# A change to a kernel

A Trainium2 kernel in raw Bass. Each change is traced through the code before it is run; then its result is given, and at the end why.

## The inputs

From the reference program:

~~~python
kernel_name = 'mk_adj_preln_d4_adj_r2_356be4'
~~~

The reference program's inputs, by name, type and shape:

~~~text
x: float32 [2048, 512]
adj: float32 [2048, 2048]
L0_gnn_W_seq: float32 [512, 512]
L0_gnn_a1: float32 [32]
L0_gnn_a2: float32 [32]
L0_gnn_W_out: float32 [512, 512]
L0_gnn_b_out: float32 [512]
L1_gnn_W: float32 [8, 512, 64]
L1_gnn_a1: float32 [8, 64]
L1_gnn_a2: float32 [8, 64]
L1_gnn_W1: float32 [256, 512]
L1_gnn_b1: float32 [256]
L1_gnn_W2: float32 [128, 256]
L1_gnn_b2: float32 [128]
L1_gnn_W3: float32 [256, 128]
L1_gnn_b3: float32 [256]
L1_gnn_W4: float32 [512, 256]
L1_gnn_b4: float32 [512]
L2_gnn_adj_scaling_factor: float32 []
L2_gnn_weight: float32 [512, 512]
L2_gnn_wgt_alpha: float32 []
L2_gnn_act_alpha: float32 []
L2_gnn_act_alpha2: float32 []
~~~

## The kernel

This version passes the check below. Parts that the changes do not touch are left out, as marked.

~~~python
from contextlib import ExitStack, contextmanager
import numpy as np
import concourse.bass as bass
from concourse import mybir
ALU = mybir.AluOpType
ACT = mybir.ActivationFunctionType
AXX = mybir.AxisListType.X
dt = mybir.dt
F32, F16, BF16, U8, I8, I32, FP8 = dt.float32, dt.float16, dt.bfloat16, dt.uint8, dt.int8, dt.int32, dt.float8e4
ds = bass.ds
P = 128
N, D = 2048, 512
NT = N // P
KT = D // P
CH = 4
NC = NT // CH
CW = CH * P
BANK = 512
MAGIC = 1.5 * 2.0 ** 23
EDGE = 64.0
VSCALE = 16.0
LO = 2048.0
EPS = 1e-5
# ... lines 24 to 30 left out
class Ring:
    def __init__(self, sem, depth):
        self.sem, self.depth = sem, depth
    def fill(self, eng):
        eng.sem_inc(self.sem, self.depth)
    def free(self, eng, t):
        eng.wait_ge(self.sem, t + 1)
    def over(self, eng, t):
        eng.wait_ge(self.sem, t + 1 + self.depth)
class Chain:
    def __init__(self, eng, sem, start=0):
        self.eng, self.sem, self.count = eng, sem, start
    def __call__(self, ins):
        ins.then_inc(self.sem, 1)
        self.count = self.count + 1
        self.eng.wait_ge(self.sem, self.count)
# ... lines 47 to 51 left out
def scope(nc, ctx):
    def sb(name, shape, dtype):
        return ctx.enter_context(nc.sbuf_tensor(name, shape, dtype))
    def pb(name, shape, dtype=F32):
        return ctx.enter_context(nc.psum_tensor(name, shape, dtype))
    def sem(name):
        SEMS.append(nc.alloc_semaphore(name))
# ... lines 59 to 196 stand in the diff
        act.wait_ge(s_var, 1)
        act.activation(k.sd[:], k.rv[:], ACT.Sqrt).then_inc(s_sd, 1)
        return
    dve.tensor_scalar(k.rv[:], k.mv[:, :, 1], EPS, None, ALU.add).then_inc(s_var, 1)
# ... lines 201 to 204 left out
def newton(dve, did, r, v, tmp):
    did(dve.tensor_tensor(tmp, r, r, ALU.mult))
    did(dve.tensor_tensor(tmp, tmp, v, ALU.mult))
    did(dve.tensor_scalar(tmp, tmp, -0.5, 1.5, ALU.mult, ALU.add))
    did(dve.tensor_tensor(r, r, tmp, ALU.mult))
LN_STEPS = 6
def project(nc, k, i):
    H = k.heads[i]
    with ExitStack() as ctx:
        sb, pb, sem = scope(nc, ctx)
        w = sb(f"pw{i}", [P, KT, D], F32)
        h = [sb(f"ph{i}_{s}", [P, D], F32) for s in range(2)]
        hT = [sb(f"phT{i}_{s}", [P, KT, CW], F32) for s in range(2)]
        hs = sb(f"phs{i}", [P, NC, KT], F32)
        hb = sb(f"phb{i}", [P, KT, P], F32)
        psT = [pb(f"ppsT{i}_{s}", [P, KT, P]) for s in range(2)]
        psV = [pb(f"ppsV{i}_{s}", [P, D]) for s in range(2)]
        psR = [pb(f"ppsR{i}_{s}", [P, CW]) for s in range(2)]
        w_in, s_var, s_sd, s_ln = (sem(f"p{n}{i}") for n in ("w_in", "var", "sd", "ln"))
        h_ready, v_ready, r_ready, m_ready = (sem(f"p{n}{i}") for n in ("h_ready", "v_ready", "r_ready", "m_ready"))
# ... lines 225 to 270 stand in the diff
            ln_finish(k, act, None, s_var, s_sd)
            act.wait_ge(s_ln, LN_STEPS)
            def norm_to(t, b):
# ... lines 274 to 276 left out
                act.activation(h[b][:], k.X[:, ds(t, 1), :].rearrange("p t n -> p (t n)"), ACT.Relu,
                               bias=k.nmr[:, ds(t, 1)], scale=k.rstd[:, ds(t, 1)]).then_inc(h_ready, 1)
            def values(t, b):
                act.wait_ge(v_ready, t + 1)
                act.activation(k.V[:, ds(t, 1), :].rearrange("p t n -> p (t n)"), psV[b][:], ACT.Copy).then_inc(v_taken.sem, 1)
            def degrees(t, s):
                act.wait_ge(s8_diag, t + 1)
                if not (isinstance(t, int) and t == 0):
                    act.wait_ge(deg_moved, t)
                passed(act, act_passed)
                act.activation(junk[:], S8[s][:].bitcast(FP8), ACT.Copy, accum_out=dsum[:]).then_inc(s8_deg, 1)
                act.wait_ge(s8_deg, t + 1)
                passed(act, act_passed)
                act.activation(k.deg[:, ds(t, 1)], dsum[:], ACT.Copy).then_inc(deg_moved, 1)
            def chunk(c):
                for s in range(CH):
# ... lines 293 to 328 stand in the diff
                for s in range(CH):
                    t = 4 * c + s
                    dve.wait_ge(t_done, t + 1)
# ... lines 332 to 380 stand in the diff
            def turn(c, s):
                t = 4 * c + s
                pe.wait_ge(h_ready, t + 1)
                hT_taken.free(pe, t)
                for f in range(KT):
                    last = pe.transpose(psT[s % 2][:, f, :], h[s % 2][:, f * P:(f + 1) * P], k.ident[:])
                last.then_inc(t_done, 1)
            def values(c, s, b):
                t = 4 * c + s
                hT_taken.over(pe, t)
                v_taken.free(pe, t)
                for f in range(KT):
                    last = pe.matmul(psV[s % 2][:], hT[b][:, f, s * P:(s + 1) * P], w[:, f, :], start=(f == 0), stop=(f == KT - 1))
                last.then_inc(v_ready, 1)
            for c in range(NC):
                b = c % 2
                turn(c, 0)
                for s in range(CH):
                    if s + 1 < CH:
# ... lines 400 to 417 stand in the diff
        sb, pb, sem = scope(nc, ctx)
        f4 = sb(f"f4_{i}", [P, N], F32)
        f2 = sb(f"f2_{i}", [64, N], F32)
        t0 = sb(f"ft_{i}", [H, N], F32)
        t1 = sb(f"fu_{i}", [H, N], F32)
        t2 = sb(f"fv_{i}", [H, N], F32)
# ... lines 424 to 429 stand in the diff
        def _(sp):
            sp.dma_start(k.a_dram[0:H, :], k.arow[0:H, :]).then_inc(s_o, 16)
            sp.wait_ge(s_o, 16)
        @block.gpsimd
        def _(pool):
            pool.memset(f4[:], 0.0).then_inc(s_z, 1)
            pool.memset(f2[:], 0.0).then_inc(s_z, 1)
        @block.vector
        def _(dve):
# ... lines 439 to 442 left out
            did(dve.tensor_scalar(t0[:], k.arow[0:H, :], mx[:, 0:1], 1.0 - SLOPE, ALU.add, ALU.mult))
            did(dve.tensor_scalar(t1[:], t0[:], 0.0, None, ALU.min))
            did(dve.tensor_scalar(t2[:], t0[:], -1.0, 0.0, ALU.mult, ALU.min))
# ... lines 446 to 451 stand in the diff
                dve.wait_ge(s_t, 2)
                dve.tensor_copy(k.rc[:, q, :, 0:H], ps4[:, :, 32 * q:32 * q + H])
                dve.tensor_scalar(k.cc[:, q, :, 0:H], ps4[:, :, 64 + 32 * q:64 + 32 * q + H], VSCALE, None, ALU.mult)
        @block.scalar
        def _(act):
            act.wait_ge(s_z, 1)
            act.wait_ge(s_d, 3)
            act.activation(f4[64:64 + H, :], k.brow[0:H, :], ACT.Exp, bias=mx[:, 1:2]).then_inc(s_e, 1)
            act.activation(f4[96:96 + H, :], k.brow[0:H, :], ACT.Exp, bias=mx[:, 2:3], scale=SLOPE).then_inc(s_e, 1)
            act.wait_ge(s_d, 6)
            act.activation(f4[0:H, :], t1[:], ACT.Exp).then_inc(s_e, 1)
            act.activation(f4[32:32 + H, :], t2[:], ACT.Exp).then_inc(s_e, 1)
        @block.tensor
        def _(pe):
            pe.wait_ge(s_b, 2)
# ... lines 467 to 472 stand in the diff
            last.then_inc(s_t, 1)
def attend(nc, k, i):
    H = k.heads[i]
# ... lines 476 to 484 left out
    with ExitStack() as ctx:
        sb, pb, sem = scope(nc, ctx)
# ... lines 487 to 490 left out
        S = 3 if len(cg) < G else 2
# ... lines 492 to 506 left out
        block = ctx.enter_context(nc.Block())
        def started(n, lag=0):
            return not isinstance(n, int) or n >= lag
        def running(n, lag=0):
# ... lines 511 to 711 left out
        sb, pb, sem = scope(nc, ctx)
        w = sb("wout", [P, KT, D], F32)
        bias = sb("bout", [P, D], F32)
# ... lines 715 to 718 left out
        psT = [pb(f"o_psT{s}", [P, KT, P]) for s in range(2)]
        psO = [pb(f"o_psO{s}", [P, D]) for s in range(2)]
        w_in, x_in, x_out = sem("o_w_in"), sem("o_x_in"), sem("o_x_out")
# ... lines 722 to 725 left out
        block = ctx.enter_context(nc.Block())
# ... lines 727 to 738 left out
            def tile(c, s, first):
                t = 4 * c + s
                if not (first and s < 2):
                    pool.wait_ge(t_done, t - 1)
                pool.tensor_copy(o[s % 2][:], k.V[:, ds(t, 1), :].rearrange("p t n -> p (t n)")).then_inc(o_copied, 1)
# ... lines 744 to 751 left out
            def turn(c, s):
                t = 4 * c + s
                pe.wait_ge(o_copied, t + 1)
                oT_taken.free(pe, t)
                for f in range(KT):
                    last = pe.transpose(psT[s % 2][:, f, :], o[s % 2][:, f * P:(f + 1) * P], k.ident[:])
                last.then_inc(t_done, 1)
# ... lines 759 to 768 left out
            def chunk(c):
                turn(c, 0)
                for s in range(CH):
                    if s + 1 < CH:
                        turn(c, s + 1)
                    product(c, s)
# ... lines 775 to 821 left out
def aggregate(dve, k, st_made):
    dve.wait_ge(st_made, NT)
    for t in range(NT):
        dve.bn_aggr(k.mv[:, t, :], k.bn6[:, t, :])
def finish1(nc, k):
    with ExitStack() as ctx:
        sb, pb, sem = scope(nc, ctx)
        w1 = sb("w1", [P, 4, 256], F32)
        w2 = sb("w2", [P, 2, P], F32)
# ... lines 831 to 834 left out
        st = [sb(f"m_st{s}", [P, D], F32) for s in range(2)]
# ... lines 836 to 842 left out
        psT = [pb(f"m_psT{s}", [P, KT, P]) for s in range(2)]
        psM = [pb(f"m_psM{s}", [P, CW]) for s in range(2)]
        psO = [pb(f"m_psO{s}", [P, D]) for s in range(CH)]
        w_in, x_in, st_made, x_made = sem("m_w_in"), sem("m_x_in"), sem("m_stats"), sem("m_x")
        steps, e_made, en_made, t_done = sem("m_steps"), sem("m_exp"), sem("m_enc"), sem("m_turned")
        layer, relu, p_done, z_made = sem("m_layer"), sem("m_relu"), sem("m_product"), sem("m_z")
        eT_made, at8_in = sem("m_eT_made"), sem("m_at8_in")
        block = ctx.enter_context(nc.Block())
# ... lines 851 to 970 left out
def support(nc, k):
    AHEAD = 2
    with ExitStack() as ctx:
        sb, pb, sem = scope(nc, ctx)
# ... lines 975 to 978 left out
        psT = [pb(f"q_psT{s}", [P, KT, 2 * P], BF16) for s in range(2)]
# ... lines 980 to 984 left out
        block = ctx.enter_context(nc.Block())
# ... lines 986 to 990 left out
        def exists(t):
            return not isinstance(t, int) or t < NT
        def before(t, lag):
            return not isinstance(t, int) or t >= lag
# ... lines 995 to 1012 left out
            def quantise(t, s):
                a = y[s % 2][:]
                did = Chain(dve, y_steps, 2 * t)
                dve.wait_ge(y_made, t + 1)
                did(dve.tensor_scalar(a, a, sc[:, 11:12], 1.0, ALU.mult, ALU.min))
                did(dve.tensor_scalar(a, a, 15.0, MAGIC, ALU.mult, ALU.add))
                dve.tensor_scalar(k.Q[:, ds(t, 1), :].rearrange("p t n -> p (t n)"), a, -MAGIC, None, ALU.add).then_inc(q_made, 1)
# ... lines 1020 to 1034 left out
            def chunk(c):
                for s in range(CH):
                    t = CH * c + s
                    pool.wait_ge(h_capped, t + 1)
                    passed(pool, pool_passed)
                    pool.tensor_scalar(h[s][:], h[s][:], 15.0, MAGIC, ALU.mult, ALU.add).then_inc(h_rounded, 1)
# ... lines 1041 to 1045 left out
            def norm(t, s):
                if before(t, CH):
                    act.wait_ge(x_ready, t - (CH - 1))
                    passed(act, act_passed)
                act.activation(h[s][:], k.X[:, ds(t, 1), :].rearrange("p t n -> p (t n)"), ACT.Relu,
                               bias=k.nmr[:, ds(t, 1)], scale=k.rstd[:, ds(t, 1)]).then_inc(h_ready, 1)
# ... lines 1052 to 1075 left out
        def _(pe):
# ... lines 1077 to 1083 left out
            def chunk(c):
# ... lines 1085 to 1098 left out
def propagate(nc, k):
    with ExitStack() as ctx:
        sb, pb, sem = scope(nc, ctx)
        S8 = sb("S8", [P, NT, N], U8)
# ... lines 1103 to 1106 left out
        dinv, dt_, dm, fac = (sb(f"l_{n}", [P, NT], F32) for n in ("dinv", "dtmp", "dzs", "dys"))
        zero_if = sb("l_guard", [P, NT], F32)
        ps = pb("l_ps", [P, 8, BANK])
        a_in = [sem(f"l_a_in{q}") for q in range(4)]
        names = ("deg_steps", "col", "prod", "stats", "ln", "sd", "z", "zhi", "zlo", "taken")
# ... lines 1112 to 1118 stand in the diff
                sp.dma_start(S8[:, 4 * q:4 * q + 4, :], k.s8_dram[q * CW:(q + 1) * CW, :].rearrange("(t p) n -> p t n", p=P)).then_inc(a_in[q], 16)
            with sp.Fori(0, NT) as t:
                sp.wait_ge(taken, 2 * NT + t + 1)
                sp.dma_start(k.out[ds(P * t, P), :], k.X[:, ds(t, 1), :].rearrange("p t n -> p (t n)")).then_inc(s_out, 16)
            sp.wait_ge(s_out, 16 * NT)
# ... lines 1124 to 1126 left out
        def _(pool):
            def columns(r, t, s, src, first):
                if not (first and s < 2):
                    pool.wait_ge(p_done, NT * r + t - 1)
                pool.tensor_copy(col[s % 2][:].bitcast(I32), src[:].bitcast(I32)[:, :, ds(t * 32, 32)]).then_inc(c_made, 1)
# ... lines 1132 to 1188 left out
        def _(dve):
# ... lines 1190 to 1192 left out
            dve.wait_ge(root, 1)
# ... lines 1194 to 1202 left out
            def residual(t):
                dve.wait_ge(p_done, t + 1)
                dve.scalar_tensor_tensor(k.X[:, t, :], ps[:, t % 8, :], k.scal[:, 7:8], k.X[:, t, :], ALU.mult, ALU.add).then_inc(taken, 1)
# ... lines 1206 to 1225 stand in the diff
                    dve.wait_ge(z_hi, t + 1)
                    dve.tensor_tensor(Z[:, t, 1, :], zf[t % CH][:], Z[:, t, 0, :], ALU.subtract).then_inc(z_lo, 1)
            for c in range(NC):
# ... lines 1229 to 1234 left out
            with every(dve, 0, NT, 2) as t:
                for s in range(2):
                    dve.wait_ge(p_done, NT + t + (s + 1))
                    dve.tensor_scalar(zf[s][:], ps[:, 4 * s, :], fac[:, ds(t + s, 1)], None, ALU.mult).then_inc(taken, 1)
                    dve.wait_ge(z_hi, NT + t + (s + 1))
                    dve.tensor_tensor(Y[:, ds(t + s, 1), 1, :].rearrange("p t n -> p (t n)"), zf[s][:],
                                      Y[:, ds(t + s, 1), 0, :].rearrange("p t n -> p (t n)"), ALU.subtract).then_inc(z_lo, 1)
# ... lines 1242 to 1250 left out
def program(nc, args, out):
    SEMS.clear()
    k = Kept()
    k.x, k.adj, k.w = args["x"], args["adj"], [args["W0"], args["W1"]]
# ... lines 1255 to 1258 left out
    k.s_adj, k.s_wgt, k.s_act, k.s_act2, k.w2 = args["s_adj"], args["s_wgt"], args["s_act"], args["s_act2"], args["w2"]
    k.out = out
    k.heads = (16, 8)
# ... lines 1262 to 1266 left out
    k.a8_dram = nc.dram_tensor("a8_dram", [N, N], U8, kind="Internal").ap()
    k.at8_dram = nc.dram_tensor("at8_dram", [P, NT, N], U8, kind="Internal").ap()
    k.s8_dram = nc.dram_tensor("s8_dram", [N, N], U8, kind="Internal").ap()
    k.x1_dram = nc.dram_tensor("x1_dram", [N, D], F32, kind="Internal").ap()
    k.a_dram = nc.dram_tensor("a_dram", [HM, N], F32, kind="Internal").ap()
    with ExitStack() as ctx:
        sb, pb, sem = scope(nc, ctx)
# ... lines 1274 to 1280 stand in the diff
        k.wq = sb("wq", [P, KT, D], BF16)
        k.wab = sb("wab", [P, 2, KT, 64], F32)
        k.scal = sb("scal", [P, 12], F32)
        k.bn6 = sb("bn6", [P, NT, 6], F32)
        k.mv = sb("mv", [P, NT, 2], F32)
        k.rv, k.sd, k.rstd, k.nmr = (sb(n, [P, NT], F32) for n in ("rv", "sd", "rstd", "nmr"))
        k.meanV = sb("meanV", [P, D], F32)
# ... lines 1288 to 1290 left out
        k.V = sb("V", [P, NT, D], F32)
        for i in range(2):
            with ExitStack() as rows:
                sr = scope(nc, rows)[0]
                k.X = sr(f"X_{i}", [P, NT, D], F32)
                k.arow, k.brow = sr(f"arow{i}", [HM, N], F32), sr(f"brow{i}", [HM, N], F32)
                if i == 0:
# ... lines 1298 to 1304 stand in the diff
        k.X = sb("X_2", [P, NT, D], F32)
        finish1(nc, k)
# ... lines 1307 to 1334 left out
~~~

## The check

Each version is built for the chip and then run in the instruction-level simulator with its race detector on. The run must end, and the outputs must be finite and agree with the reference within bounds. A version can fail by a data race, a semaphore race, a deadlock, NaN or inf, wrong values, a read of memory that it has not written, or a refusal by the build. The simulator fills memory that was never written with NaN and refuses most reads of bytes that still belong to an earlier tile.

## Change 1, to the kernel above

~~~diff
--- before.py
+++ after.py
@@ -59,138 +59,223 @@
         return SEMS[-1]
     return sb, pb, sem
 def prepare(nc, k):
+    H = k.heads[0]
     with ExitStack() as ctx:
         sb, pb, sem = scope(nc, ctx)
-        stage = [sb(f"stage{s}", [P, N], F32) for s in range(4)]
+        stage = [sb(f"stage{s}", [P, N], F32) for s in range(CH)]
+        ab = [sb(f"ab{s}", [P, N], BF16) for s in range(2)]
         a8 = [sb(f"a8_{s}", [P, N], U8) for s in range(2)]
-        wl = [sb(f"wl{i}", [P, KT, D], F32) for i in range(2)]
-        av = sb("av", [P, 4, D], F32)
-        prod = [sb(f"prod{b}", [P, KT, D], F32) for b in range(2)]
-        onesb = sb("onesb", [P, P], BF16)
-        adj_ps = pb("adj_ps", [P, 8, BANK])
-        adj_in = [sem(f"adj_in{s}") for s in range(4)]
+        w = sb("w0", [P, KT, D], F32)
+        av = sb("av0", [P, 2, D], F32)
+        prod = [k.V[:, NT - KT * (j + 1):NT - KT * j, :] for j in range(2)]
+        h = [sb(f"h0_{s}", [P, D], F32) for s in range(2)]
+        hT = [sb(f"hT0_{s}", [P, KT, P], F32) for s in range(2)]
+        ps_a = pb("adj_ps", [P, 2, NT, P], BF16)
+        psT = pb("h_ps", [P, KT, P])
+        psV = [pb(f"v_ps{s}", [P, D]) for s in range(2)]
+        psR = pb("r_ps", [P, 2, P])
+        adj_in = [sem(f"adj_in{s}") for s in range(CH)]
         a8_out = [sem(f"a8_out{s}") for s in range(2)]
-        ready, setup = sem("consts_ready"), sem("consts_setup")
-        wl_in, sc_in, x_in, x_stat = sem("wl_in"), sem("sc_in"), sem("x_in"), sem("x_stat")
-        turned, made, cnt, emp = sem("adj_turned"), sem("a8_made"), sem("edges_counted"), sem("empty_made")
-        multiplied, folded = sem("w_multiplied"), sem("w_folded")
-        cleared = sem("wab_cleared")
-        taken = Ring(sem("adj_taken"), 2)
+        x_in = [sem(f"x_in{c}") for c in range(NC)]
+        consts, setup, cleared, wl_in, sc_in = (sem(f"s_{n}") for n in ("consts", "setup", "cleared", "wl_in", "sc_in"))
+        ab_made, a_turned, a_taken, a8_made = (sem(f"s_{n}") for n in ("ab_made", "adj_turned", "adj_taken", "a8_made"))
+        multiplied, folded = sem("s_multiplied"), sem("s_folded")
+        stats, stats_in, ln, sd_made = (sem(f"s_{n}") for n in ("stats", "stats_in", "ln", "sd"))
+        h_made, h_turned, hT_made, v_done, v_taken, r_done, r_taken = (
+            sem(f"s_{n}") for n in ("h", "h_turned", "hT", "v_done", "v_taken", "r_done", "r_taken"))
+        k.at8_out = sem("at8_out")
         block = ctx.enter_context(nc.Block())
         @block.sync
         def _(sp):
-            def tiles(c):
-                for s in range(CH):
-                    sp.wait_ge(turned, 4 * c + (s - 3))
-                    sp.wait_ge(made, 4 * c + (s - 3))
-                    sp.dma_start(stage[s][:], k.adj[ds(512 * c + 128 * s, P), :]).then_inc(adj_in[s], 16)
-            for s in range(4):
+            def tokens(c):
+                sp.dma_start(k.X[:, CH * c:CH * c + CH, :], k.x[CW * c:CW * c + CW, :].rearrange("(t p) n -> p t n", p=P)).then_inc(x_in[c], 16)
+            tokens(0)
+            sp.dma_start(w[:], k.w[0].rearrange("(k p) n -> p k n", p=P)).then_inc(wl_in, 16)
+            for j in range(2):
+                sp.dma_start(av[:, j, :], k.a[0][j].unsqueeze(0).to_broadcast([P, D])).then_inc(wl_in, 16)
+            for s in range(CH):
                 sp.dma_start(stage[s][:], k.adj[s * P:(s + 1) * P, :]).then_inc(adj_in[s], 16)
-            for i in range(2):
-                for j in range(2):
-                    sp.dma_start(av[:, 2 * i + j, :], k.a[i][j].unsqueeze(0).to_broadcast([P, D])).then_inc(wl_in, 16)
-            tiles(1)
-            sp.dma_start(wl[0][:], k.w[0].rearrange("(k p) n -> p k n", p=P)).then_inc(wl_in, 16)
-            sp.dma_start(wl[1][:], k.w[1].rearrange("(k p) n -> p k n", p=P)).then_inc(wl_in, 16)
-            sp.dma_start(k.X[:], k.x.rearrange("(t p) n -> p t n", p=P)).then_inc(x_in, 16)
+                if s:
+                    tokens(s)
             for i, ap in enumerate((k.s_adj, k.s_wgt, k.s_act, k.s_act2)):
                 sp.dma_start(k.scal[:, i:i + 1], ap.unsqueeze(0).to_broadcast([P, 1])).then_inc(sc_in, 16)
-            with sp.Fori(2, NC) as c:
-                tiles(c)
+            with sp.Fori(1, NC) as c:
+                for s in range(CH):
+                    sp.wait_ge(ab_made, 4 * c + (s - 3))
+                    sp.wait_ge(a8_made, 4 * c + (s - 3))
+                    sp.dma_start(stage[s][:], k.adj[ds(512 * c + 128 * s, P), :]).then_inc(adj_in[s], 16)
+            sp.wait_ge(sc_in, 64)
         @block.gpsimd
         def _(pool):
             pool.memset(k.ident[:], 0.0).then_inc(setup, 1)
             pool.memset(k.identb[:], 0.0).then_inc(setup, 1)
-            pool.memset(k.ones[:], 1.0).then_inc(ready, 1)
-            pool.memset(onesb[:], 1.0).then_inc(ready, 1)
+            pool.memset(k.ones[:], 1.0).then_inc(consts, 1)
             pool.wait_ge(setup, 2)
             for m in (k.ident, k.identb):
                 pool.affine_select(out=m[:], in_=m[:], compare_op=ALU.not_equal, fill=1.0, base=0,
-                                   pattern=[[-1, P]], channel_multiplier=1).then_inc(ready, 1)
+                                   pattern=[[-1, P]], channel_multiplier=1).then_inc(consts, 1)
+            pool.wait_ge(wl_in, 48)
+            pool.tensor_tensor(prod[1], w[:], av[:, 1, :].unsqueeze(1).to_broadcast([P, KT, D]), ALU.mult).then_inc(multiplied, 1)
             for c in range(NC):
                 for s in range(CH):
-                    pool.wait_ge(made, 4 * c + (s + 1))
-                    pool.dma_start(k.a8_dram[512 * c + 128 * s:512 * c + 128 * s + P, :], a8[s % 2][:]).then_inc(a8_out[s % 2], 16)
-                for v in ((), (0,), (1,), (2, 3))[c]:
-                    if v == 0:
-                        pool.wait_ge(wl_in, 96)
-                    if v >= 2:
-                        pool.wait_ge(folded, KT * (v - 1))
-                    pool.tensor_tensor(prod[v % 2][:], wl[v // 2][:], av[:, v, :].unsqueeze(1).to_broadcast([P, KT, D]),
-                                       ALU.mult).then_inc(multiplied, 1)
+                    pool.wait_ge(a8_made, CH * c + s + 1)
+                    pool.dma_start(k.a8_dram[CW * c + P * s:CW * c + P * (s + 1), :], a8[s % 2][:]).then_inc(a8_out[s % 2], 16)
+                pool.wait_ge(a_taken, CH * c + CH)
+                pool.dma_start(k.at8_dram[:, :, CW * c:CW * (c + 1)], k.AT8[:, :, CW * c:CW * (c + 1)]).then_inc(k.at8_out, 16)
             for s in range(2):
                 pool.wait_ge(a8_out[s], 16 * NT // 2)
-            pool.wait_ge(sc_in, 64)
+        @block.vector
+        def _(dve):
+            def statistics(t):
+                dve.wait_ge(x_in[t // CH], 16)
+                dve.bn_stats(k.bn6[:, t, :], k.X[:, t, :]).then_inc(stats, 1)
+            def for_pe(t):
+                dve.wait_ge(adj_in[t % CH], 16 * (t // CH) + 16)
+                if t >= 2:
+                    dve.wait_ge(a_turned, t - 1)
+                dve.tensor_copy(ab[t % 2][:], stage[t % CH][:]).then_inc(ab_made, 1)
+            def transposed(t):
+                dve.wait_ge(a_turned, t + 1)
+                dve.tensor_scalar(k.AT8[:, :, P * t:P * (t + 1)], ps_a[:, t % 2], EDGE, None, ALU.mult).then_inc(a_taken, 1)
+            def h_transposed(t):
+                dve.wait_ge(h_turned, t + 1)
+                if t >= 2:
+                    dve.wait_ge(r_done, t - 1)
+                dve.tensor_copy(hT[t % 2][:], psT[:]).then_inc(hT_made, 1)
+            def rows(t):
+                dve.wait_ge(r_done, t + 1)
+                dve.tensor_copy(k.arow[0:H, P * t:P * (t + 1)], psR[0:H, t % 2, :])
+                dve.tensor_copy(k.brow[0:H, P * t:P * (t + 1)], psR[32:32 + H, t % 2, :]).then_inc(r_taken, 1)
+            def norm(c):
+                chunk_norm(dve, k, c, stats, stats_in, Chain(dve, ln, CHUNK_LN * c), sd_made)
+            dve.memset(k.wab[:], 0.0).then_inc(cleared, 1)
+            for t in range(CH):
+                statistics(t)
+            norm(0)
+            dve.wait_ge(wl_in, 48)
+            dve.tensor_tensor(prod[0], w[:], av[:, 0, :].unsqueeze(1).to_broadcast([P, KT, D]), ALU.mult).then_inc(folded, 1)
+            h_transposed(0)
+            dve.wait_ge(folded, 1)
+            dve.wait_ge(cleared, 1)
+            fold(dve, k, 0, 0, prod[0]).then_inc(folded, 1)
+            for_pe(0)
+            dve.wait_ge(multiplied, 1)
+            fold(dve, k, 0, 1, prod[1]).then_inc(folded, 1)
+            for t in range(NT):
+                if t + 1 < NT:
+                    h_transposed(t + 1)
+                    for_pe(t + 1)
+                if t:
+                    rows(t - 1)
+                transposed(t)
+                c, s = divmod(t, CH)
+                if c + 1 < NC and s < 2:
+                    statistics(CH * (c + 1) + 2 * s)
+                    statistics(CH * (c + 1) + 2 * s + 1)
+                if c + 1 < NC and s == 1:
+                    norm(c + 1)
+            rows(NT - 1)
+            dve.wait_ge(a8_made, NT)
+            dve.tensor_scalar(k.ecol[:, 0:NT], k.rowcnt[:], 0.0, None, ALU.is_equal).then_inc(cleared, 1)
+            dve.wait_ge(cleared, 2)
+            dve.tensor_scalar(k.ecol[:, NT:2 * NT], k.ecol[:, 0:NT], -1.0, 1.0, ALU.mult, ALU.add)
         @block.scalar
         def _(act):
-            def tile(c, s, first):
-                act.wait_ge(adj_in[s], 16 * c + 16)
-                if not (first and s < 2):
-                    act.wait_ge(a8_out[s % 2], 32 * c + 16 * (s // 2))
-                act.activation(a8[s % 2][:], stage[s][:], ACT.Copy, scale=EDGE,
-                               accum_out=k.rowcnt[:, ds(4 * c + s, 1)]).then_inc(made, 1)
-            for s in range(CH):
-                tile(0, s, True)
-            with act.Fori(1, NC) as c:
-                for s in range(CH):
-                    tile(c, s, False)
+            def root(c):
+                cs = slice(CH * c, CH * c + CH)
+                act.wait_ge(ln, CHUNK_LN * c + 1)
+                act.activation(k.sd[:, cs], k.rv[:, cs], ACT.Sqrt).then_inc(sd_made, 1)
+                act.wait_ge(ln, CHUNK_LN * (c + 1))
+            def normed(t):
+                if t % CH == 0:
+                    root(t // CH)
+                if t >= 2:
+                    act.wait_ge(h_turned, t - 1)
+                act.activation(h[t % 2][:], k.X[:, t, :], ACT.Relu, bias=k.nmr[:, t:t + 1], scale=k.rstd[:, t:t + 1]).then_inc(h_made, 1)
+            def straight(t):
+                act.wait_ge(adj_in[t % CH], 16 * (t // CH) + 16)
+                if t >= 2:
+                    act.wait_ge(a8_out[t % 2], 16 * (t // 2))
+                act.activation(a8[t % 2][:], stage[t % CH][:], ACT.Copy, scale=EDGE, accum_out=k.rowcnt[:, t:t + 1]).then_inc(a8_made, 1)
+            def values(t):
+                act.wait_ge(v_done, t + 1)
+                act.activation(k.V[:, t, :], psV[t % 2][:], ACT.Copy).then_inc(v_taken, 1)
+            for t in range(2):
+                normed(t)
+            for t in range(NT):
+                if t + 2 < NT:
+                    normed(t + 2)
+                straight(t)
+                values(t)
         @block.tensor
         def _(pe):
-            pe.wait_ge(ready, 4)
-            with pe.Fori(0, NC) as c:
-                for s in range(CH):
-                    pe.wait_ge(adj_in[s], 16 * c + 16)
-                    taken.free(pe, 4 * c + s)
+            def exists(t):
+                return not isinstance(t, int) or t < NT
+            def before(t, lag):
+                return not isinstance(t, int) or t >= lag
+            def turn(t, s):
+                pe.wait_ge(h_made, t + 1)
+                if before(t, 1):
+                    pe.wait_ge(hT_made, t)
+                for f in range(KT):
+                    last = pe.transpose(psT[:, f, :], h[s % 2][:, f * P:(f + 1) * P], k.ident[:])
+                last.then_inc(h_turned, 1)
+            def chunk(c):
+                for s in range(CH):
+                    t = CH * c + s
+                    b = s % 2
+                    if exists(t + 1):
+                        turn(t + 1, s + 1)
+                    pe.wait_ge(hT_made, t + 1)
+                    if before(t, 2):
+                        pe.wait_ge(v_taken, t - 1)
+                    for f in range(KT):
+                        last = pe.matmul(psV[b][:], hT[b][:, f, :], w[:, f, :], start=(f == 0), stop=(f == KT - 1))
+                    last.then_inc(v_done, 1)
+                    if isinstance(t, int) and t == 0:
+                        pe.wait_ge(folded, 3)
+                    if before(t, 2):
+                        pe.wait_ge(r_taken, t - 1)
+                    for f in range(KT):
+                        last = pe.matmul(psR[0:64, b, :], k.wab[:, 0, f, :], hT[b][:, f, :], start=(f == 0), stop=(f == KT - 1))
+                    last.then_inc(r_done, 1)
+                    pe.wait_ge(ab_made, t + 1)
+                    if before(t, 2):
+                        pe.wait_ge(a_taken, t - 1)
                     for j in range(NT):
-                        last = pe.transpose(adj_ps[:, (s % 2) * 4 + j // 4, (j % 4) * P:(j % 4 + 1) * P],
-                                            stage[s][:, j * P:(j + 1) * P], k.ident[:])
-                    last.then_inc(turned, 1)
-            taken.over(pe, NT - 1)
-            for q in range(NC):
-                for j in range(NT):
-                    last = pe.matmul(adj_ps[:, q, :], onesb[:], k.AT8[:, j, q * CW:(q + 1) * CW].bitcast(FP8),
-                                     start=(j == 0), stop=(j == NT - 1))
-                last.then_inc(cnt, 1)
-        @block.vector
-        def _(dve):
-            taken.fill(dve)
-            dve.memset(k.wab[:], 0.0).then_inc(cleared, 1)
-            def fold(c):
-                i, j = c // 2, c % 2
-                H = k.heads[i]
-                if c == 0:
-                    dve.wait_ge(cleared, 1)
-                dve.wait_ge(multiplied, c + 1)
-                for f in range(KT):
-                    dve.tensor_reduce(k.wab[:, i, f, 32 * j:32 * j + H],
-                                      prod[c % 2][:, f, :].rearrange("p (h d) -> p h d", h=H), AXX, ALU.add).then_inc(folded, 1)
-            for c in range(NC):
-                for s in range(CH):
-                    dve.wait_ge(turned, 4 * c + s + 1)
-                    dve.tensor_scalar(k.AT8[:, :, CW * c + P * s:CW * c + P * (s + 1)],
-                                      adj_ps[:, (s % 2) * 4:(s % 2) * 4 + 4, :].rearrange("p b (j r) -> p (b j) r", r=P),
-                                      EDGE, None, ALU.mult).then_inc(taken.sem, 1)
-                    if c >= 2:
-                        if c == 2 and s == 0:
-                            dve.wait_ge(x_in, 16)
-                        for t in range(2 * (CH * (c - 2) + s), 2 * (CH * (c - 2) + s) + 2):
-                            dve.bn_stats(k.bn6[:, t, :], k.X[:, t, :]).then_inc(x_stat, 1)
-                if c > 1:
-                    fold(c - 2)
-            aggregate(dve, k, x_stat)
-            fold(NC - 2)
-            fold(NC - 1)
-            for q in range(NC):
-                dve.wait_ge(cnt, q + 1)
-                dve.tensor_scalar(k.empty[:, q * CW:(q + 1) * CW], adj_ps[:, q, :], 0.0, EDGE, ALU.is_equal,
-                                  ALU.mult).then_inc(emp, 1)
-            dve.wait_ge(made, NT)
-            dve.tensor_scalar(k.ecol[:, 0:NT], k.rowcnt[:], 0.0, None, ALU.is_equal).then_inc(emp, 1)
-            dve.wait_ge(emp, NC + 1)
-            dve.tensor_scalar(k.ecol[:, NT:2 * NT], k.ecol[:, 0:NT], -1.0, 1.0, ALU.mult, ALU.add)
-def fill_empty(dve, k):
+                        last = pe.transpose(ps_a[:, b, j, :], ab[b][:, j * P:(j + 1) * P], k.identb[:])
+                    last.then_inc(a_turned, 1)
+            pe.wait_ge(consts, 3)
+            pe.wait_ge(wl_in, 48)
+            turn(0, 0)
+            chunk(0)
+            with pe.Fori(1, NC - 1) as c:
+                chunk(c)
+            chunk(NC - 1)
+CHUNK_LN = 7
+def chunk_norm(dve, k, c, stats, stats_in, did, sd_made, scale=None):
+    cs = slice(CH * c, CH * c + CH)
+    rs, nm = k.rstd[:, cs], k.nmr[:, cs]
+    dve.wait_ge(stats, CH * c + CH)
+    for t in range(CH * c, CH * c + CH):
+        last = dve.bn_aggr(k.mv[:, t, :], k.bn6[:, t, :])
+    last.then_inc(stats_in, 1)
+    dve.wait_ge(stats_in, c + 1)
+    did(dve.tensor_scalar(k.rv[:, cs], k.mv[:, cs, 1], EPS, None, ALU.add))
+    dve.wait_ge(sd_made, c + 1)
+    did(dve.reciprocal(rs, k.sd[:, cs]))
+    newton(dve, did, rs, k.rv[:, cs], k.sd[:, cs])
+    if scale is not None:
+        did(dve.tensor_tensor(rs, rs, scale, ALU.mult))
+    did(dve.scalar_tensor_tensor(nm, k.mv[:, cs, 0], -1.0, rs, ALU.mult, ALU.mult))
+def fold(dve, k, i, j, prod):
+    H = k.heads[i]
+    for f in range(KT):
+        last = dve.tensor_reduce(k.wab[:, i, f, 32 * j:32 * j + H], prod[:, f, :].rearrange("p (h d) -> p h d", h=H), AXX, ALU.add)
+    return last
+def fill_empty(dve, k, empty):
     a = k.AT8[:].bitcast(I32)
-    e = k.empty[:].bitcast(I32).unsqueeze(1).to_broadcast([P, NT, N // 4])
+    e = empty[:].bitcast(I32).unsqueeze(1).to_broadcast([P, NT, N // 4])
     return dve.tensor_tensor(a, a, e, ALU.bitwise_xor)
 def ln_finish(k, act, dve, s_var, s_sd, did=None):
     if act is not None:
@@ -225,46 +310,57 @@
         s_ms = sem(f"p_ms{i}")
         t_done = sem(f"p_turned{i}")
         hT_taken, v_taken, r_taken = Ring(sem(f"p_hT{i}"), 2), Ring(sem(f"p_v{i}"), 2), Ring(sem(f"p_r{i}"), 2)
-        if i == 0:
-            S8 = [sb(f"S8_{s}", [P, N], U8) for s in range(CH)]
-            I4 = sb("I4", [P, P], FP8)
-            junk = sb("junk", [P, N], BF16)
-            dsum = sb("dsum", [P, 1], F32)
-            s8_in, s8_out = ([sem(f"{n}{s}") for s in range(CH)] for n in ("s8_in", "s8_out"))
-            s8_sum, s8_diag, s8_deg, i4 = sem("s8_sum"), sem("s8_diag"), sem("s8_deg"), sem("i4")
-            at8_out, deg_moved = sem("at8_out"), sem("deg_moved")
-        else:
-            wt = sb("wt", [P, KT, D], F32)
-            sq = sb("wt_squares", [P, KT * D], F32)
-            st = sb("wstat", [P, 8], F32)
-            psW = pb("w_ps", [P, 2])
-            w2_in, wsum, wsq, wtot, wsteps, wroot = (sem(n) for n in ("w2_in", "w_sums", "w_squares", "w_totals", "w_steps", "w_root"))
-            wflat = wt[:].rearrange("p k n -> p (k n)")
+        S8 = [sb(f"S8_{s}", [P, N], U8) for s in range(CH)]
+        I4 = sb("I4", [P, P], FP8)
+        junk = sb("junk", [P, N], BF16)
+        dsum = sb("dsum", [P, 1], F32)
+        s8_in, s8_out = ([sem(f"{n}{s}") for s in range(CH)] for n in ("s8_in", "s8_out"))
+        s8_sum, s8_diag, s8_deg, i4 = sem("s8_sum"), sem("s8_diag"), sem("s8_deg"), sem("i4")
+        deg_moved = sem("deg_moved")
+        AT = [sb(f"AT_{s}", [P, N], U8) for s in range(CH)]
+        av = sb("av1", [P, 2, D], F32)
+        prod = sb("prod1", [P, KT, D], F32)
+        multiplied, cleared, av_in = sem("p_multiplied"), sem("p_cleared"), sem("p_av_in")
+        wt = sb("wt", [P, KT, D], F32)
+        sq = sb("wt_squares", [P, KT * D], BF16)
+        st = sb("wstat", [P, 8], F32)
+        psW = pb("w_ps", [P, 2])
+        w2_in, wsum, wsq, wtot, wsteps, wroot = (sem(n) for n in ("w2_in", "w_sums", "w_squares", "w_totals", "w_steps", "w_root"))
+        wflat = wt[:].rearrange("p k n -> p (k n)")
         act_passed = sem(f"p_act_passed{i}")
         block = ctx.enter_context(nc.Block())
         @block.sync
         def _(sp):
             sp.dma_start(w[:], k.w[i].rearrange("(k p) n -> p k n", p=P)).then_inc(w_in, 16)
-            if i == 0:
-                for s in range(CH):
-                    sp.dma_start(S8[s][:], k.a8_dram[s * P:(s + 1) * P, :]).then_inc(s8_in[s], 16)
-                sp.dma_start(k.at8_dram, k.AT8[:]).then_inc(at8_out, 16)
-                with sp.Fori(0, NC - 1) as c:
-                    for s in range(CH):
-                        sp.wait_ge(s8_diag, 4 * c + (s + 1))
-                        sp.dma_start(k.s8_dram[ds(CW * c + P * s, P), :], S8[s][:]).then_inc(s8_out[s], 16)
-                    for s in range(CH):
-                        sp.wait_ge(s8_out[s], 16 * c + 16)
-                        sp.wait_ge(s8_deg, 4 * c + (s + 1))
-                        sp.dma_start(S8[s][:], k.a8_dram[ds(CW * c + (CW + P * s), P), :]).then_inc(s8_in[s], 16)
-                for s in range(CH):
-                    sp.wait_ge(s8_diag, NT - CH + s + 1)
-                    sp.dma_start(k.s8_dram[N - CW + P * s:N - CW + P * (s + 1), :], S8[s][:]).then_inc(s8_out[s], 16)
-                for s in range(CH):
-                    sp.wait_ge(s8_out[s], 16 * NC)
-                sp.wait_ge(at8_out, 16)
-            else:
-                sp.dma_start(wt[:], k.w2.rearrange("(k p) n -> p k n", p=P)).then_inc(w2_in, 16)
+            for j in range(2):
+                sp.dma_start(av[:, j, :], k.a[i][j].unsqueeze(0).to_broadcast([P, D])).then_inc(av_in, 16)
+            sp.dma_start(wt[:], k.w2.rearrange("(k p) n -> p k n", p=P)).then_inc(w2_in, 16)
+            def both(c, s):
+                sp.dma_start(S8[s][:], k.a8_dram[ds(CW * c + P * s, P), :]).then_inc(s8_in[s], 16)
+                sp.dma_start(AT[s][:], k.at8_dram[:, ds(CH * c + s, 1), :].rearrange("p t n -> p (t n)")).then_inc(s8_in[s], 16)
+            for s in range(CH):
+                both(0, s)
+            with sp.Fori(0, NC - 1) as c:
+                for s in range(CH):
+                    sp.wait_ge(s8_diag, 4 * c + (s + 1))
+                    sp.dma_start(k.s8_dram[ds(CW * c + P * s, P), :], S8[s][:]).then_inc(s8_out[s], 16)
+                for s in range(CH):
+                    sp.wait_ge(s8_out[s], 16 * c + 16)
+                    sp.wait_ge(s8_deg, 4 * c + (s + 1))
+                    both(c + 1, s)
+            for s in range(CH):
+                sp.wait_ge(s8_diag, NT - CH + s + 1)
+                sp.dma_start(k.s8_dram[N - CW + P * s:N - CW + P * (s + 1), :], S8[s][:]).then_inc(s8_out[s], 16)
+            for s in range(CH):
+                sp.wait_ge(s8_out[s], 16 * NC)
+        @block.gpsimd
+        def _(pool):
+            pool.wait_ge(w_in, 16)
+            pool.wait_ge(av_in, 32)
+            for j in range(2):
+                if j:
+                    pool.wait_ge(cleared, 1)
+                pool.tensor_tensor(prod[:], w[:], av[:, j, :].unsqueeze(1).to_broadcast([P, KT, D]), ALU.mult).then_inc(multiplied, 1)
         @block.scalar
         def _(act):
             v_taken.fill(act)
@@ -293,36 +389,32 @@
                     t = CH * c + s
                     if not (isinstance(c, int) and c == NC - 1 and s >= 2):
                         norm_to(t + 2, s % 2)
-                    if i == 0 and not (isinstance(c, int) and c == 0 and s == 0):
+                    if not (isinstance(c, int) and c == 0 and s == 0):
                         degrees(t - 1, (s - 1) % CH)
                     values(t, s % 2)
             for t in range(2):
                 norm_to(t, t)
             for c in range(NC):
-                if i == 1 and c == 2:
+                if c == 2:
                     act.wait_ge(wsteps, 2)
                     act.activation(sq[:], wflat, ACT.Square, accum_out=st[:, 2:3]).then_inc(wsq, 1)
                 chunk(c)
-            if i == 1:
-                act.wait_ge(wsteps, 3)
-                act.activation(st[:, 4:5], st[:, 3:4], ACT.Sqrt).then_inc(wroot, 1)
-            if i == 0:
-                degrees(NT - 1, CH - 1)
+            degrees(NT - 1, CH - 1)
+            act.wait_ge(wsteps, 3)
+            act.activation(st[:, 4:5], st[:, 3:4], ACT.Sqrt).then_inc(wroot, 1)
         @block.vector
         def _(dve):
             hT_taken.fill(dve)
             r_taken.fill(dve)
             ln_finish(k, None, dve, s_var, s_sd, Chain(dve, s_ln))
-            if i == 0:
-                dve.tensor_scalar(I4[:], k.ident[:], 4.0, None, ALU.mult, saturate=False).then_inc(i4, 1)
-                dve.wait_ge(i4, 1)
+            dve.tensor_scalar(I4[:], k.ident[:], 4.0, None, ALU.mult, saturate=False).then_inc(i4, 1)
+            dve.wait_ge(i4, 1)
             def symmetric(c, s):
                 t = 4 * c + s
                 a = S8[s][:].bitcast(FP8)
                 b = S8[s][:, ds(t * P, P)].bitcast(FP8)
-                dve.wait_ge(s8_in[s], 16 * c + 16)
-                dve.tensor_tensor(a, a, k.AT8[:, ds(t, 1), :].rearrange("p t n -> p (t n)").bitcast(FP8), ALU.add,
-                                  saturate=False).then_inc(s8_sum, 1)
+                dve.wait_ge(s8_in[s], 32 * c + 32)
+                dve.tensor_tensor(a, a, AT[s][:].bitcast(FP8), ALU.add, saturate=False).then_inc(s8_sum, 1)
                 dve.wait_ge(s8_sum, t + 1)
                 dve.tensor_tensor(b, b, I4[:], ALU.add, saturate=False).then_inc(s8_diag, 1)
             def chunk(c, b):
@@ -332,49 +424,47 @@
                     if s == 0 and c >= 2:
                         dve.wait_ge(r_ready, c - 1)
                     dve.tensor_copy(hT[b][:, :, s * P:(s + 1) * P], psT[s % 2][:]).then_inc(hT_taken.sem, 1)
-                    if i == 0 and c + s:
+                    if c + s:
                         symmetric(*divmod(CH * c + s - 1, CH))
-                if i == 0 and c == NC - 1:
+                if c == 0:
+                    for j in range(2):
+                        dve.wait_ge(multiplied, j + 1)
+                        fold(dve, k, i, j, prod).then_inc(cleared, 1)
+                if c == NC - 1:
                     symmetric(c, CH - 1)
-                    dve.wait_ge(s8_diag, NT)
-                    dve.wait_ge(at8_out, 16)
-                    fill_empty(dve, k)
-                if i == 1:
-                    hT_taken.over(dve, 4 * c + 3)
-                    dve.tensor_reduce(hs[:, ds(c, 1), :].rearrange("p c k -> p (c k)"), hT[b][:], AXX, ALU.add).then_inc(s_ms, 1)
+                hT_taken.over(dve, 4 * c + 3)
+                dve.tensor_reduce(hs[:, ds(c, 1), :].rearrange("p c k -> p (c k)"), hT[b][:], AXX, ALU.add).then_inc(s_ms, 1)
                 dve.wait_ge(r_ready, c + 1)
                 dve.tensor_copy(k.arow[0:H, ds(CW * c, CW)], psR[b][0:H, :])
                 dve.tensor_copy(k.brow[0:H, ds(CW * c, CW)], psR[b][32:32 + H, :]).then_inc(r_taken.sem, 1)
-            if i == 1:
-                quantise = Chain(dve, wsteps)
-                dve.wait_ge(w2_in, 16)
-                dve.tensor_reduce(st[:, 0:1], wflat, AXX, ALU.add).then_inc(wsum, 1)
+            quantise = Chain(dve, wsteps)
+            dve.wait_ge(w2_in, 16)
+            dve.tensor_reduce(st[:, 0:1], wflat, AXX, ALU.add).then_inc(wsum, 1)
             for c in range(NC):
                 chunk(c, c % 2)
-                if i == 1 and c == 1:
+                if c == 1:
                     dve.wait_ge(wtot, 1)
                     quantise(dve.tensor_scalar(st[:, 1:2], psW[:, 0:1], 1.0 / (D * D), None, ALU.mult))
                     quantise(dve.tensor_scalar(wflat, wflat, st[:, 1:2], None, ALU.subtract))
-                if i == 1 and c == 3:
+                if c == 3:
                     dve.wait_ge(wtot, 2)
                     quantise(dve.tensor_scalar(st[:, 3:4], psW[:, 1:2], 1.0 / (D * D - 1), None, ALU.mult))
-            if i == 1:
-                dve.wait_ge(s_ms, NC)
-                dve.tensor_tensor(hs[:, 0:2, :], hs[:, 0:2, :], hs[:, 2:4, :], ALU.add).then_inc(s_ms, 1)
-                dve.wait_ge(s_ms, NC + 1)
-                dve.tensor_tensor(hs[:, 0, :], hs[:, 0, :], hs[:, 1, :], ALU.add).then_inc(s_ms, 1)
-                dve.wait_ge(s_ms, NC + 2)
-                for f in range(KT):
-                    dve.tensor_scalar(hb[:, f, :], k.ones[:], hs[:, 0, f:f + 1], 1.0 / N, ALU.mult, ALU.mult).then_inc(s_ms, 1)
-                dve.wait_ge(wroot, 1)
-                quantise(dve.reciprocal(st[:, 5:6], st[:, 4:5]))
-                quantise(dve.reciprocal(st[:, 6:7], k.scal[:, 1:2]))
-                quantise(dve.tensor_scalar(wflat, wflat, st[:, 5:6], st[:, 6:7], ALU.mult, ALU.mult))
-                quantise(dve.tensor_scalar(wflat, wflat, 1.0, -1.0, ALU.min, ALU.max))
-                quantise(dve.tensor_scalar(wflat, wflat, 7.0, MAGIC, ALU.mult, ALU.add))
-                quantise(dve.tensor_scalar(k.wq[:].rearrange("p k n -> p (k n)"), wflat, -MAGIC, None, ALU.add))
-                dve.wait_ge(m_ready, 1)
-                dve.tensor_copy(k.meanV[:], psV[0][:])
+            dve.wait_ge(s_ms, NC)
+            dve.tensor_tensor(hs[:, 0:2, :], hs[:, 0:2, :], hs[:, 2:4, :], ALU.add).then_inc(s_ms, 1)
+            dve.wait_ge(s_ms, NC + 1)
+            dve.tensor_tensor(hs[:, 0, :], hs[:, 0, :], hs[:, 1, :], ALU.add).then_inc(s_ms, 1)
+            dve.wait_ge(s_ms, NC + 2)
+            for f in range(KT):
+                dve.tensor_scalar(hb[:, f, :], k.ones[:], hs[:, 0, f:f + 1], 1.0 / N, ALU.mult, ALU.mult).then_inc(s_ms, 1)
+            dve.wait_ge(wroot, 1)
+            quantise(dve.reciprocal(st[:, 5:6], st[:, 4:5]))
+            quantise(dve.reciprocal(st[:, 6:7], k.scal[:, 1:2]))
+            quantise(dve.tensor_scalar(wflat, wflat, st[:, 5:6], st[:, 6:7], ALU.mult, ALU.mult))
+            quantise(dve.tensor_scalar(wflat, wflat, 1.0, -1.0, ALU.min, ALU.max))
+            quantise(dve.tensor_scalar(wflat, wflat, 7.0, MAGIC, ALU.mult, ALU.add))
+            quantise(dve.tensor_scalar(k.wq[:].rearrange("p k n -> p (k n)"), wflat, -MAGIC, None, ALU.add))
+            dve.wait_ge(m_ready, 1)
+            dve.tensor_copy(k.meanV[:], psV[0][:])
         @block.tensor
         def _(pe):
             pe.wait_ge(w_in, 16)
@@ -400,18 +490,19 @@
                         turn(c, s + 1)
                     values(c, s, b)
                 r_taken.free(pe, c)
+                if c == 0:
+                    pe.wait_ge(cleared, 2)
                 for f in range(KT):
                     last = pe.matmul(psR[b][0:64, :], k.wab[:, i, f, :], hT[b][:, f, :], start=(f == 0), stop=(f == KT - 1))
                 last.then_inc(r_ready, 1)
-                if i == 1 and c in (0, 2):
+                if c in (0, 2):
                     pe.wait_ge(wsum if c == 0 else wsq, 1)
                     pe.matmul(psW[:, c // 2:c // 2 + 1], k.ones[:], st[:, c:c + 1], start=True, stop=True).then_inc(wtot, 1)
-            if i == 1:
-                v_taken.over(pe, NT - 1)
-                pe.wait_ge(s_ms, NC + 2 + KT)
-                for f in range(KT):
-                    last = pe.matmul(psV[0][:], hb[:, f, :], w[:, f, :], start=(f == 0), stop=(f == KT - 1))
-                last.then_inc(m_ready, 1)
+            v_taken.over(pe, NT - 1)
+            pe.wait_ge(s_ms, NC + 2 + KT)
+            for f in range(KT):
+                last = pe.matmul(psV[0][:], hb[:, f, :], w[:, f, :], start=(f == 0), stop=(f == KT - 1))
+            last.then_inc(m_ready, 1)
 def factors(nc, k, i):
     H = k.heads[i]
     with ExitStack() as ctx:
@@ -424,6 +515,11 @@
         mx = sb(f"fm_{i}", [H, 4], F32)
         ps4 = pb(f"fps4_{i}", [P, NT, P])
         ps2 = pb(f"fps2_{i}", [P, NT, 64])
+        if i == 0:
+            empty = sb("empty", [P, N], U8)
+            marks = sb("marks", [P, NT, P], F32)
+            psE = pb("empty_ps", [P, 2, CW])
+            e_diag, e_done, e_made = sem("f_e_diag"), sem("f_e_done"), sem("f_e_made")
         s_d, s_e, s_z, s_t, s_o, s_b = (sem(f"f_{n}{i}") for n in ("dve", "exp", "zero", "turned", "out", "rows"))
         block = ctx.enter_context(nc.Block())
         @block.sync
@@ -446,6 +542,16 @@
             dve.wait_ge(s_z, 2)
             dve.tensor_copy(f2[0:H, :], k.brow[0:H, :]).then_inc(s_b, 1)
             dve.tensor_scalar(f2[32:32 + H, :], k.brow[0:H, :], -1.0, None, ALU.mult).then_inc(s_b, 1)
+            if i == 0:
+                for t in range(NT):
+                    last = dve.tensor_scalar(marks[:, t, :], k.ident[:], k.ecol[:, t:t + 1], None, ALU.mult)
+                last.then_inc(e_diag, 1)
+                for c in range(NC):
+                    dve.wait_ge(e_done, c + 1)
+                    dve.tensor_scalar(empty[:, CW * c:CW * (c + 1)], psE[:, c % 2, :], EDGE, None, ALU.mult).then_inc(e_made, 1)
+                dve.wait_ge(e_made, NC)
+                dve.wait_ge(k.at8_out, 16 * NC)
+                fill_empty(dve, k, empty)
             dve.wait_ge(s_t, 1)
             dve.tensor_copy(k.bc[:, :, :, 0:H], ps2[:].rearrange("p t (q r) -> p q t r", q=2)[:, :, :, 0:H])
             for q in range(2):
@@ -467,6 +573,13 @@
             for t in range(NT):
                 last = pe.transpose(ps2[:, t, :], f2[:, t * P:(t + 1) * P], k.ident[0:64, 0:64])
             last.then_inc(s_t, 1)
+            if i == 0:
+                pe.wait_ge(e_diag, 1)
+                for c in range(NC):
+                    if c >= 2:
+                        pe.wait_ge(e_made, c - 1)
+                    pe.matmul(psE[:, c % 2, :], k.ones[:], marks[:, CH * c:CH * c + CH, :].rearrange("p t n -> p (t n)"),
+                              start=True, stop=True).then_inc(e_done, 1)
             pe.wait_ge(s_e, 4)
             for t in range(NT):
                 last = pe.transpose(ps4[:, t, :], f4[:, t * P:(t + 1) * P], k.ident[:])
@@ -1112,7 +1225,7 @@
         deg_steps, c_made, p_done, stats, ln, sd_made, z_made, z_hi, z_lo, taken = (sem(f"l_{n}") for n in names)
         s_out, root, s_scal, stats_in, pe_passed = (sem(f"l_{n}") for n in ("out", "root", "scal", "stats_in", "pe_passed"))
         block = ctx.enter_context(nc.Block())
-        LNS = 8
+        LNS = CHUNK_LN + 1
         @block.sync
         def _(sp):
             for q in range(4):
@@ -1206,20 +1319,7 @@
                 dve.wait_ge(taken, t + 1)
                 dve.bn_stats(k.bn6[:, t, :], k.X[:, t, :]).then_inc(stats, 1)
             def norm(c):
-                did = Chain(dve, ln, LNS * c)
-                cs = slice(CH * c, CH * c + CH)
-                rs, nm = k.rstd[:, cs], k.nmr[:, cs]
-                dve.wait_ge(stats, CH * c + CH)
-                for t in range(CH * c, CH * c + CH):
-                    last = dve.bn_aggr(k.mv[:, t, :], k.bn6[:, t, :])
-                last.then_inc(stats_in, 1)
-                dve.wait_ge(stats_in, c + 1)
-                did(dve.tensor_scalar(k.rv[:, cs], k.mv[:, cs, 1], EPS, None, ALU.add))
-                dve.wait_ge(sd_made, c + 1)
-                did(dve.reciprocal(rs, k.sd[:, cs]))
-                newton(dve, did, rs, k.rv[:, cs], k.sd[:, cs])
-                did(dve.tensor_tensor(rs, rs, dm[:, cs], ALU.mult))
-                did(dve.scalar_tensor_tensor(nm, k.mv[:, cs, 0], -1.0, rs, ALU.mult, ALU.mult))
+                chunk_norm(dve, k, c, stats, stats_in, Chain(dve, ln, LNS * c), sd_made, dm[:, CH * c:CH * c + CH])
             def low(c):
                 for t in range(CH * c, CH * c + CH):
                     dve.wait_ge(z_made, t + 1)
@@ -1274,7 +1374,6 @@
         k.ident, k.ones = sb("ident", [P, P], F32), sb("ones", [P, P], F32)
         k.identb = sb("identb", [P, P], BF16)
         k.AT8 = sb("AT8", [P, NT, N], U8)
-        k.empty = sb("empty", [P, N], U8)
         k.ecol = sb("ecol", [P, 2 * NT], F32)
         k.rowcnt = sb("rowcnt", [P, NT], F32)
         k.deg = sb("deg", [P, NT], F32)
@@ -1298,7 +1397,7 @@
                     prepare(nc, k)
                 else:
                     finish0(nc, k)
-                project(nc, k, i)
+                    project(nc, k, i)
                 factors(nc, k, i)
             attend(nc, k, i)
         release(nc)
~~~

### Trace

1. The diff, in order.
- `prepare`: rewritten for layer 0. It adds `ab`, `h`, `hT`, `ps_a`, `psT`, `psV`, `psR`, per-chunk `x_in`, and `k.at8_out`. `prod` now lies in `k.V`.
- `chunk_norm`, `fold`, `fill_empty(dve, k, empty)`: new or moved helpers, with `CHUNK_LN = 7`.
- `project`: all layer-0 and layer-1 parts are unconditional. New are `AT`, `av1`, `prod1`, a gpsimd block and `cleared`; `sq` becomes BF16, and `s8_in` is now counted by 32.
- `factors`: for `i == 0`, adds `empty`, `marks`, `psE`, three semaphores and `fill_empty`.
- `propagate`: calls `chunk_norm`, with `LNS = CHUNK_LN + 1`.
- `program`: drops `k.empty`; `project` moves under the `else`.

2. PSUM space. In `prepare`, `ps_a` takes 2·16·128·2 = 8192 B (4 banks), `psT` 1 bank, `psV` 2, and `psR` 2·128·4 = 1024 B (1 bank). That is 8 banks. `project` has 2+2+2+1 = 7. `factors` has 8192+4096+4096 = 16384 B, exactly 8. All fit.

3. SBUF in `project(1)`. The new scope is `w` 8192, `h` 4096, `hT` 16384, `hs` 64, `hb` 2048, `S8` 8192, `I4` 128, `junk` 4096, `dsum` 4, `AT` 8192, `av` 4096, `prod` 8192, `wt` 8192, `sq` 4096, `st` 32, which sums to 76004 B. The printed kept tensors come to about 125 KB with `X`, `V`, `AT8` and the rows. Lines 1288 to 1290 are left out, so the total cannot be formed. The printed part, about 201 KB, is below about 208 KiB.

4. Does `prod` in `k.V` collide with `values`? `prod[0]` is V[12:16] and `prod[1]` is V[8:12]. ACT writes V[8] after `v_done` 9, and PE passed `pe.wait_ge(folded, 3)` at t = 0. `folded` counts the product, fold 0 and fold 1, so it reaches 3. Both regions have been read by then; this closes.

5. `chunk_norm` counts: add, reciprocal, four Newton steps and the final scalar_tensor_tensor make 7. `root(c)` waits 7c+1 and then 7(c+1). In propagate the scale adds one, giving 8. The counts agree.

6. Staging. For c = 1, s = 0, SP waits `ab_made` 1 and `a8_made` 1, so both readers of tile 0 are done. For c = 3, s = 3 the waits are 12, which covers tile 11. `a8_out[t % 2]` needs 16·(t//2); at t = 15 that is 112, the seven earlier stores. `ab[t % 2]` at t = 2 waits `a_turned` 1. All close.

7. Can the loop of DVE, ACT and PE lock? DVE at t = 1 runs `norm(1)`, which waits on `root(1)`. ACT reaches it in `normed(4)`, at its iteration 2, after `straight(1)` and `values(1)`. `values(1)` needs V(1), which needs `h_made` 3 (`normed(2)`, ACT iteration 0) and `hT_made` 2, already given. Middle trip t = 5: `norm(2)` needs ACT to finish iteration 5. The pool's wait there is `a_taken` 4, already given. At t = 15, `exists(16)` is false and DVE issues neither `h_transposed(16)` nor `for_pe(16)`. No cycle.

8. Buffers of the token path. `psT` is single, and `turn(t+1)` waits `hT_made` t+1. `hT[t % 2]` is rewritten after `r_done` t-1, when R(t-2) and V(t-2) are done. `h[t % 2]` waits `h_turned` t-1. `psV` waits `v_taken` t-1 and has one bank each. `ps_a` halves are 4096 B, two whole banks each, and wait `a_taken` t-1. These close by bank as well as by byte.

9. `psR`: is its pair of slots also safe by bank? Slot b starts at byte 512·b, so both slots are in one 2 KiB bank. PE writes `psR[0:64, b, :]` after only `pe.wait_ge(r_taken, t - 1)`, which covers `rows(t-2)`. DVE's `rows(t-1)` reads `psR[0:H, ...]` and `psR[32:32 + H, ...]`, quadrants 0 and 1, the same ones PE writes.
   - t = 1: PE has no `r_taken` wait. Its waits before R(1) are `h_made` 3, `hT_made` 1 and then 2. DVE runs `rows(0)` in iteration 1, after `h_transposed(2)` and `for_pe(2)`.
   - t = 6: R(6) waits `r_taken` 5, which is `rows(4)`. `rows(5)` comes in DVE iteration 6 after `for_pe(7)`, which waits `a_turned` 6. PE gave that before V(6).
   - t = 15: R(15) waits `r_taken` 14, and `rows(14)` is free to run.

10. Could another edge order step 9? R(t) would have to wait for something DVE issues after `rows(t-1)`. The next is `transposed(t)`, whose count t+1 PE needs only for tile t+2. In the other direction, `rows(t-1)` waits `r_done` t, which is R(t-1), not R(t). Neither direction is ordered. The columns are disjoint, so the bytes do not clash. But the Trainium skill, PSUM page, states that a TensorE write and a VectorE read in the same bank and 32-partition quadrant collide even at disjoint columns, with a hardware error and wrong reads.

11. Is an overlap plausible in time? When PE finishes tile t-1, DVE does `transposed(t-1)` over 2048 elements, sometimes `bn_stats` twice and a norm chain of dependent small operations, then two copies, then `rows(t-1)`. PE meanwhile does four transposes, four fp32 matmuls of 512 columns and R(t). The two lengths are of the same order and vary with t, so overlap is likely on some tile. Accumulation bits are not hurt: R(t-1) is complete before R(t) starts.

12. Empty rows. `marks` is the identity times `ecol`; ones times `marks` gives `ecol` of each column, broadcast, times 64 as before. `psE[:, c % 2, :]` uses a whole bank per slot, and c = 2 waits `e_made` 1. `fill_empty` waits `k.at8_out` 64, the total of four stores. This closes.

13. `project(1)`. `at8_dram` was saved before the filling, so `AT[s]` holds the plain transpose that `symmetric` needs. `s8_in[s]` 32c+32 is the full total of both loads. `prod` is rewritten after `cleared` 1. PE waits `cleared` 2, and DVE gives it before its own `r_ready` wait. `wsteps` 2 comes after DVE chunk 1, needed by ACT before chunk 2; `wsq` then frees PE, and `wtot` 2 frees DVE. No cycle.

14. `sq` in BF16 is only the discarded elementwise output; the sum goes to fp32 `st[:, 2:3]`. `k.deg` and `s8_dram` are now made in layer 1. Their readers before that, if any, are in left-out lines.

15. Weighing. The dataflow, counts and values close. The one fault left is `psR`: R(t) on TensorE against `rows(t-1)` on VectorE, same bank and quadrants, with no order at any t from 1 to 15. How finely the race detector looks at banks is the uncertainty; a byte-level detector would let it through. The forecast is a PSUM bank conflict in `prepare`.

Verdict before the run: it fails with a data race (chance of passing: 42 in 100).

### Result

The version failed with a data race.

~~~text
PsumBankConflict: PSUM bank conflict (core 0): DVE READ(r_ps) and the earlier PE WRITE(r_ps) both use PSUM bank 7, partitions 0-31, and nothing orders them: the earlier instruction is PE instruction #44 and engine DVE is only synchronized with PE instructions through #36.
Prior Instruction I-661 :  PE Matmult out=[dt.float32@r_ps_set+128:[[256, 64], [1, 128]]] in=[dt.float32@hT0_1_set+384:[[512, 128], [1, 128]], dt.float32@wab_set+192:[[512, 128], [1, 64]]] start_tensor_calc=False stop_tensor_calc=True tile_size=(128, 64) tile_position=(0, 0)  update:S[s_r_done]++1
Current Instruction I-241 : DVE TensorCopy wait:S[s_r_done]>=1 out=[dt.float32@arow0_set:[[2048, 16], [1, 128]]] in=[dt.float32@r_ps_set:[[256, 16], [1, 128]]] 
~~~

## Trying a fix

Steps 9 and 10 found this: PE #44 writes slot 1 of `r_ps` for tile 1 while `rows(0)` reads slot 0, both in bank 7, partitions 0-31; DVE is synchronized only through #36. With eight banks full, `R(t)` must wait for `rows(t-1)`.

~~~diff
--- before.py
+++ after.py
@@ -235,6 +235,6 @@
                     if isinstance(t, int) and t == 0:
                         pe.wait_ge(folded, 3)
-                    if before(t, 2):
-                        pe.wait_ge(r_taken, t - 1)
+                    if before(t, 1):
+                        pe.wait_ge(r_taken, t)
                     for f in range(KT):
                         last = pe.matmul(psR[0:64, b, :], k.wab[:, 0, f, :], hT[b][:, f, :], start=(f == 0), stop=(f == KT - 1))
~~~

`rows(t-1)` already waits for `R(t-1)`, and `R(t)` now waits for `rows(t-1)`, so bank 7 has one user at a time. The new risk is a deadlock. Before `rows(t-1)`, DVE needs `h_turned` t+2, which `turn(t+1)` gives ahead of `R(t)`, and `a_turned` t and `r_done` t from the previous tile. The norm chain needs only values that precede `R(t)`. No cycle appears, and no space is added; a fault hidden in later stages remains possible. Chance of passing: 82 in 100.

The patched version passed the check.

The run confirms that waiting for `rows(t-1)` removes the reported conflict and that the feared deadlock does not occur in the simulator; the patched version was not run on a chip. The patch cures the fault, since the missing order is supplied. It gives up the overlap of R(t) with `rows(t-1)`, so the second slot of `psR` no longer lets PE run ahead. The words "must wait" in the try are too strong: the Trainium skill's PSUM page lets two engines use different quadrants of one bank at the same time, so a second slot on partitions 64-127 might also have kept the two apart. That was not tried.

## Why change 1 failed

The Trainium skill's PSUM page gives the rule: two engines on one bank and 32-partition quadrant must be ordered, even at disjoint columns. Before the change, layer 0 used the `psR` of `project`, two tiles of `[P, CW]` fp32, each a whole bank, so a wait by slot was also a wait by bank.

A chip is exposed too: the page reports a collision error and wrong reads when such accesses coincide (not run here).

The trace in hindsight. Steps 9 and 10 decided it. Step 9's list of waits at t = 1 is not exact: in that trip `turn(2, 2)` and V(1) both wait for `hT_made` 2. That count comes from `h_transposed(1)`, which DVE issues before `rows(0)`, so the conclusion stands. Step 11's overlap in time was a guess, and the report does not need it, since the check objects to missing order. The result settles step 15's doubt about how finely the detector looks: it works by bank and partitions. The patched version keeps the same SBUF allocations, so step 3's unformed total fits, and step 14's unseen readers of `k.deg` and `s8_dram` cause no failure in this check.

To carry over. When a double-buffered PSUM tile has slots smaller than a bank, compute each slot's bank and quadrants: if two slots share a bank and a quadrant, accesses to them from different engines must be ordered, reads against reads included. Here the TensorE write of one slot must be ordered against the VectorE read of the other, not only against its own slot's last reader.
